# A change to a kernel

A Trainium2 kernel in raw Bass for eight cores. Each change is traced through the code before it is run; then its result is given, and at the end why.

## The inputs

From the reference program:

~~~python
kernel_name = 'mk_adj_resnorm_d1_adj_r2_4d41e1'
_drawn_inputs = setup_inputs
def setup_inputs(seed: int=0):
    np.random.seed(seed)
    _w = jnp.asarray
    def _rec_inputs():
        import jax
        import jax.numpy as jnp
        _gk = jax.random.key(seed)
        x = -0.003407 + 1.001 * jax.random.normal(jax.random.fold_in(_gk, 1), (64, 128, 64), jnp.float32)
        _w = (1.0 + jnp.arange(128, dtype=jnp.float32)) ** (-0.5)
        _w = _w / _w.mean()
        _pij = jnp.clip(0.125 * _w[:, None] * _w[None, :], 0.0, 1.0)
        _a = jax.random.uniform(jax.random.fold_in(_gk, 2), (64, 128, 128)) < _pij
        _a = jnp.logical_or(_a, jnp.swapaxes(_a, -1, -2))
        _a = jnp.logical_or(_a, jnp.eye(128, dtype=bool))
        _af = _a.astype(jnp.float32)
        _af = _af * jax.random.uniform(jax.random.fold_in(_gk, 3), (64, 128, 128), jnp.float32, 0.05, 0.999994)
        adj = _af
        return (x, adj)
    x, adj = _rec_inputs()
    def _L0_gnn_setup():
        import jax, jax.numpy as jnp
        import numpy as np
        B, N, F_IN, H = (4, 256, 64, 128)
        key = jax.random.key(seed)
        ks = jax.random.split(key, 14)
        s = lambda fan_in: 1.0 / np.sqrt(fan_in)
        inp = {'x': jax.random.normal(ks[0], (B, N, F_IN), dtype=jnp.float32), 'adj': jax.random.uniform(ks[1], (B, N, N), dtype=jnp.float32), 'skip_conn': 0, 'W_e1': jax.random.uniform(ks[2], (2 * F_IN, H), minval=-s(2 * F_IN), maxval=s(2 * F_IN)), 'b_e1': jax.random.uniform(ks[3], (H,), minval=-s(2 * F_IN), maxval=s(2 * F_IN)), 'W_e2': jax.random.uniform(ks[4], (H, H), minval=-s(H), maxval=s(H)), 'b_e2': jax.random.uniform(ks[5], (H,), minval=-s(H), maxval=s(H)), 'W_n1': jax.random.uniform(ks[6], (H, H), minval=-s(H), maxval=s(H)), 'b_n1': jax.random.uniform(ks[7], (H,), minval=-s(H), maxval=s(H)), 'W_n2': jax.random.uniform(ks[8], (H, H), minval=-s(H), maxval=s(H)), 'b_n2': jax.random.uniform(ks[9], (H,), minval=-s(H), maxval=s(H)), 'W_out': jax.random.uniform(ks[10], (F_IN + H, F_IN), minval=-s(F_IN + H), maxval=s(F_IN + H)), 'b_out': jax.random.uniform(ks[11], (F_IN + H,), minval=-s(F_IN + H), maxval=s(F_IN + H))[:F_IN]}
        return inp
    _L0_gnn_all = _L0_gnn_setup()
    _L0_gnn_in = {k: v for k, v in _L0_gnn_all.items() if k in ('W_e1', 'b_e1', 'W_e2', 'b_e2', 'W_n1', 'b_n1', 'W_n2', 'b_n2', 'W_out', 'b_out')}
    del _L0_gnn_all
    return {'x': x, 'adj': adj, 'L0_gnn_W_e1': _L0_gnn_in['W_e1'], 'L0_gnn_b_e1': _L0_gnn_in['b_e1'], 'L0_gnn_W_e2': _L0_gnn_in['W_e2'], 'L0_gnn_b_e2': _L0_gnn_in['b_e2'], 'L0_gnn_W_n1': _L0_gnn_in['W_n1'], 'L0_gnn_b_n1': _L0_gnn_in['b_n1'], 'L0_gnn_W_n2': _L0_gnn_in['W_n2'], 'L0_gnn_b_n2': _L0_gnn_in['b_n2'], 'L0_gnn_W_out': _L0_gnn_in['W_out'], 'L0_gnn_b_out': _L0_gnn_in['b_out']}
def setup_inputs(seed=0):
    import zlib
    import numpy as np
    out = dict(_drawn_inputs(seed))
    spreads = {}
    factors = {'L0_gnn_b_e1': 4.353, 'L0_gnn_b_n1': 8.0, 'L0_gnn_b_n2': 3.846}
    for name, (base, spread) in spreads.items():
        noise = np.random.default_rng([zlib.crc32(name.encode()), seed]).standard_normal(out[name].shape)
        drawn = base * np.exp(spread * noise) if base else spread * noise
        out[name] = jnp.asarray(drawn.astype(out[name].dtype))
    for name, factor in factors.items():
        out[name] = (out[name] * factor).astype(out[name].dtype)
    return out
~~~

## The kernel

This version passes the check below.

~~~python
from contextlib import ExitStack
import concourse.bass as bass
from concourse import mybir
ALU = mybir.AluOpType
ACT = mybir.ActivationFunctionType
F32 = mybir.dt.float32
BF16 = mybir.dt.bfloat16
CORES = 8
TJ = 8
BANK = 512
Z_RING = 3
Y_RING = 5
P_RING = 3
A_RING = 6
CHUNK = 4
FIRST_TILES = 8
WIDE = (1, 3, 5, 7, 9, 11, 13)
LAST_WIDE = (1, 3, 5, 7, 9, 11, 13)
DIRECT = ()
FIRST_Y = 3
WARM_UP = 4
DMA = 16
LN_EPS = 1e-5
GROUPS = ((0, 1), (2, 3), (4, 5), (6,), (7,))
PARTS = ((1, 5), (5, 8))
PE_EARLY = (6, 9, 16, 18, 24)
ACT_EARLY = ((0, 3), (0, 4), (1, 0), (1, 1), (1, 5))
PE_NODE = (4, 7, 10)
ACT_BIAS, ACT_PREP, ACT_NODE, ACT_ROOT = (0, 6), (1, 2), (2, 4), 5
DVE_NORM = (26, 27, 28, 29, 30)
def build_gnn(nc, x_ones, adj_t, adj_n, adj_first, pack, edge_pack, node_pack, out_pack, out):
    K, B, N = x_ones.shape
    F = K - 1
    H = edge_pack.shape[0]
    TILES = N // TJ
    PAIRS = TILES // 2
    ALL = TILES * B
    CHUNKS = ALL // CHUNK
    HALF = BANK // N
    assert N == 128 and H == 128 and TJ == 2 * HALF and CHUNK == 4 and TILES % CHUNK == 0
    assert sum(GROUPS, ()) == tuple(range(B)) and all(len(g) <= 2 for g in GROUPS)
    with ExitStack() as ctx:
        def sb(name, shape, dt=F32):
            return ctx.enter_context(nc.sbuf_tensor(name, shape, dt))
        def ps(name, shape):
            return ctx.enter_context(nc.psum_tensor(name, shape, F32))
        def sem(name):
            return ctx.enter_context(nc.semaphore(name))
        first_pack = sb("first_pack", [K, 2 * H + N])
        w_v, w_u = first_pack[:, 0:H], first_pack[:, H:2 * H]
        first_x = first_pack[:, 2 * H:2 * H + N]
        edge_sb = sb("edge_sb", [H, H + 1])
        w_e2, b_e2 = edge_sb[:, 0:H], edge_sb[:, H:H + 1]
        node_sb = sb("node_sb", [H, 2 * H + F + 2])
        w_n1, w_n2 = node_sb[:, 0:H], node_sb[:, H:2 * H]
        w_out_h = node_sb[:, 2 * H:2 * H + F]
        b_n1, b_n2 = node_sb[:, 2 * H + F:2 * H + F + 1], node_sb[:, 2 * H + F + 1:2 * H + F + 2]
        out_sb = sb("out_sb", [K, 2 * F])
        w_out_x, eye = out_sb[:, 0:F], out_sb[:, F:2 * F]
        neg_b_e2 = sb("neg_b_e2", [H, 1])
        mean_x = sb("mean_x", [K, 1])
        mean_h = sb("mean_h", [H, 1])
        spare_x = sb("spare_x", [K, F])
        spare_h = sb("spare_h", [H, F])
        x_sb = sb("x_sb", [K, B, N])
        adj_nat = sb("adj_nat", [N, B, N])
        adj_wide = sb("adj_wide", [H, A_RING, CHUNK, TJ, N])
        first_vu = sb("first_vu", [H, 2, N])
        v = sb("v", [H, B, N])
        u = sb("u", [H, B, N])
        b_wide = sb("b_wide", [H, N])
        b_rows = sb("b_rows", [N, H])
        agg = sb("agg", [H, B, N])
        y_ring = sb("y_ring", [H, Y_RING, 2 * TJ, N])
        prod = sb("prod", [H, P_RING, TJ, N])
        node1 = sb("node1", [H, 2 * N])
        node2 = sb("node2", [H, 2 * N])
        squares = sb("squares", [N, 2, F])
        total = sb("total", [N, 2])
        var4 = sb("var4", [N, 2])
        inv2 = sb("inv2", [N, 2])
        std = sb("std", [N, 2])
        rstd = sb("rstd", [N, 2])
        quarter_eps = sb("quarter_eps", [N, 1])
        y_out = sb("y_out", [N, 2, 2, F])
        root_in = sb("root_in", [N, 1])
        zeros = sb("zeros", [H, BANK], BF16)
        z_ps = ps("z_ps", [H, Z_RING, TJ, N])
        act_bank = ps("act_bank", [H, BANK])
        first_ps = act_bank[:, 0:2 * N]
        wide_sums = act_bank[:, 2 * N:4 * N].rearrange("p (s n) -> p s n", s=2)
        node_bank = ps("node_bank", [H, BANK])
        node_ps = node_bank[:, 0:2 * N]
        dev_ps = node_bank[:, 2 * N:2 * N + 2 * F]
        std2 = node_bank[:, 2 * N + 2 * F:2 * N + 2 * F + 2]
        first_pack_in = sem("first_pack_in")
        edge_pack_in = sem("edge_pack_in")
        node_pack_in = sem("node_pack_in")
        out_pack_in = sem("out_pack_in")
        x_in = sem("x_in")
        adj_nat_in = sem("adj_nat_in")
        neg_b_set = sem("neg_b_set")
        root_in_set = sem("root_in_set")
        zeros_set = sem("zeros_set")
        eps_set = sem("eps_set")
        tile_in = [sem(f"tile_in_{t}") for t in range(FIRST_TILES)]
        half_in = [sem(f"half_in_{k}") for k in range(2 * A_RING - FIRST_TILES // 2)]
        adj_in = [sem(f"adj_in_{s}") for s in range(A_RING)]
        vu_done = sem("vu_done")
        first_saved = sem("first_saved")
        early_mm = sem("early_mm")
        early_saved = sem("early_saved")
        b_wide_set = sem("b_wide_set")
        first_y_dve = sem("first_y_dve")
        first_y_act = sem("first_y_act")
        y_sum = sem("y_sum")
        y_ready = sem("y_ready")
        z_ready = sem("z_ready")
        z_free = sem("z_free")
        wide_summed = sem("wide_summed")
        wide_saved = sem("wide_saved")
        eye_added = sem("eye_added")
        means_done = sem("means_done")
        out_weights_set = sem("out_weights_set")
        node_mm = sem("node_mm")
        node_act = sem("node_act")
        squared = sem("squared")
        root_done = sem("root_done")
        norm_step = sem("norm_step")
        stored = [sem(f"stored_{s}") for s in range(2)]
        NORM = len(DVE_NORM)
        LAST = len(GROUPS) - 1
        ends = {group[-1] + 1: g for g, group in enumerate(GROUPS)}
        def wide(tile):
            return tile % TILES in (LAST_WIDE if tile // TILES == B - 1 else WIDE)
        def direct(pair):
            return pair > 2 and pair % PAIRS in DIRECT
        def relus(pair):
            return sum(not direct(n) for n in range(1, pair + 1))
        def wides(tile):
            return sum(wide(n) for n in range(tile + 1))
        def freed(tile, half):
            before = sum(1 if wide(n) else 2 for n in range(tile))
            return before + (1 if wide(tile) else half + 1)
        def vu_saves(b):
            return 0 if b == 0 else 2 if b < PARTS[1][0] else 4
        def v_of(b):
            return v[:, b, :] if b else first_vu[:, 0, :]
        def u_of(b):
            return u[:, b, :] if b else first_vu[:, 1, :]
        def flat(a):
            return a.rearrange("p b n -> p (b n)")
        block = ctx.enter_context(nc.Block())
        @block.sync
        def _(sp):
            def first_tile(t):
                dst = adj_wide[:, t // CHUNK, t % CHUNK].rearrange("p j i -> p (j i)")
                sp.dma_start(dst, adj_first[t]).then_inc(tile_in[t], DMA)
            def first_half(k):
                t = FIRST_TILES + 2 * k
                src = adj_t[t // TILES, t % TILES * TJ:(t % TILES + 2) * TJ, :].rearrange("j i -> (j i)")
                dst = adj_wide[:, t // CHUNK, t % CHUNK:t % CHUNK + 2].rearrange("p t j i -> p (t j i)")
                sp.dma_start(dst, src.partition_broadcast(H)).then_inc(half_in[k], DMA)
            def adj_chunk(c):
                sp.wait_ge(z_free, freed((c - A_RING) * CHUNK + CHUNK - 1, 1))
                b, q = divmod(c, TILES // CHUNK)
                src = adj_t[b, q * CHUNK * TJ:(q + 1) * CHUNK * TJ, :].rearrange("j i -> (j i)")
                sp.dma_start(adj_wide[:, c % A_RING].rearrange("p t j i -> p (t j i)"),
                             src.partition_broadcast(H)).then_inc(adj_in[c % A_RING], DMA)
            def store(g):
                first, size = GROUPS[g][0], len(GROUPS[g])
                sp.wait_ge(norm_step, NORM * (g + 1))
                sp.dma_start(out[first:first + size].rearrange("b n f -> n b f"), y_out[:, g % 2, 0:size, :]
                             ).then_inc(stored[g % 2], DMA)
            sp.dma_start(first_pack[:], pack).then_inc(first_pack_in, DMA)
            for t in range(5):
                first_tile(t)
            sp.dma_start(x_sb[:], x_ones).then_inc(x_in, DMA)
            for t in range(5, FIRST_TILES):
                first_tile(t)
            for k in range(len(half_in)):
                first_half(k)
                if k == 1:
                    sp.dma_start(node_sb[:], node_pack).then_inc(node_pack_in, DMA)
                    sp.dma_start(out_sb[:], out_pack).then_inc(out_pack_in, DMA)
                if k == 3:
                    sp.dma_start(adj_nat[:], adj_n).then_inc(adj_nat_in, DMA)
            for c in range(A_RING, CHUNKS):
                adj_chunk(c)
                if c == 19:
                    store(0)
                if c == 27:
                    store(1)
            for g in range(2, LAST + 1):
                store(g)
            sp.wait_ge(stored[0], DMA * (LAST // 2 + 1))
            sp.wait_ge(stored[1], DMA * ((LAST + 1) // 2))
        @block.gpsimd
        def _(pool):
            for pair in range(FIRST_Y // 2, PAIRS * B):
                b, p = divmod(pair, PAIRS)
                if pair == FIRST_Y // 2:
                    pool.wait_ge(first_saved, 1)
                if b and p == 0:
                    pool.wait_ge(early_saved, vu_saves(b))
                if pair >= Y_RING:
                    pool.wait_ge(z_ready, 4 * (pair - Y_RING + 1))
                lo, at = max(0, FIRST_Y - 2 * pair) * TJ, p * 2 * TJ
                y = y_ring[:, pair % Y_RING, lo:, :]
                shape = [H, 2 * TJ - lo, N]
                if direct(pair):
                    for n in range(2 * TJ):
                        ins = nc.gpsimd.tensor_scalar(y[:, n, :], v_of(b), u_of(b)[:, at + n:at + n + 1], 0.0,
                                                      ALU.add, ALU.max)
                    ins.then_inc(y_sum, 1)
                else:
                    each_v = v_of(b).unsqueeze(1).broadcast_to(shape)
                    each_u = u_of(b)[:, at + lo:at + 2 * TJ].unsqueeze(2).broadcast_to(shape)
                    nc.gpsimd.tensor_tensor(y, each_v, each_u, ALU.add).then_inc(y_sum, 1)
                if pair == PAIRS + 1:
                    pool.wait_ge(out_pack_in, DMA)
                    nc.gpsimd.tensor_tensor(w_out_x, w_out_x, eye, ALU.add).then_inc(eye_added, 1)
        @block.scalar
        def _(act):
            act.dma_start(edge_sb[:], edge_pack).then_inc(edge_pack_in, DMA)
            act.wait_ge(root_in_set, 1)
            nc.scalar.activation(root_in[:], root_in[:], ACT.Sqrt)
            def first_y(tile):
                for n in range(TJ):
                    j = tile * TJ + n
                    ins = nc.scalar.activation(y_ring[:, tile // 2, tile % 2 * TJ + n, :], first_vu[:, 0, :],
                                               ACT.Relu, bias=first_vu[:, 1, j:j + 1])
                    if n % HALF == HALF - 1:
                        ins.then_inc(first_y_act, 1)
            def save_early(k):
                act.wait_ge(early_mm, k + 1)
                if k == 4:
                    nc.scalar.activation(b_rows[:], node_bank[:, 0:H], ACT.Copy).then_inc(early_saved, 1)
                    return
                lo, hi = PARTS[k // 2]
                dst = flat((u if k % 2 else v)[:, lo:hi])
                nc.scalar.activation(dst, node_bank[:, 0:(hi - lo) * N], ACT.Copy).then_inc(early_saved, 1)
            def relu_y(pair):
                act.wait_ge(y_sum, pair + 1 - FIRST_Y // 2)
                slot = y_ring[:, pair % Y_RING, max(0, FIRST_Y - 2 * pair) * TJ:, :]
                nc.scalar.activation(slot, slot, ACT.Relu).then_inc(y_ready, 1)
            def sum_wide(tile):
                b, t = divmod(tile, TILES)
                act.wait_ge(z_free, freed(tile, 1))
                for n in range(TJ):
                    p = prod[:, (wides(tile) - 1) % P_RING, n, :]
                    if b == B - 1:
                        to = agg[:, b, t * TJ + n:t * TJ + n + 1]
                    else:
                        to = wide_sums[:, b % 2, t * TJ + n:t * TJ + n + 1]
                    ins = nc.scalar.activation(p, p, ACT.Copy, accum_out=to)
                ins.then_inc(wide_summed, 1)
            def save_wide(b):
                act.wait_ge(wide_summed, wides(TILES * (b + 1) - 1))
                step, count = WIDE[1] - WIDE[0], len(WIDE)
                assert WIDE == tuple(range(WIDE[0], WIDE[-1] + 1, step))
                pieces = [a.rearrange("p (t n) -> p t n", n=TJ)[:, WIDE[0]:WIDE[-1] + 1:step, :]
                          for a in (agg[:, b, :], wide_sums[:, b % 2, :])]
                nc.scalar.activation(pieces[0], pieces[1], ACT.Copy).then_inc(wide_saved, 1)
            def spread_bias():
                act.wait_ge(zeros_set, 1)
                act.wait_ge(edge_pack_in, DMA)
                nc.scalar.activation(b_wide[:], zeros[:, 0:N], ACT.Identity, bias=b_e2).then_inc(b_wide_set, 1)
            def prepare():
                act.wait_ge(node_pack_in, DMA)
                nc.scalar.activation(spare_h[:], w_out_h, ACT.Copy, scale=-1.0 / F, accum_out=mean_h[:]
                                     ).then_inc(means_done, 1)
                act.wait_ge(eye_added, 1)
                nc.scalar.activation(spare_x[:], w_out_x, ACT.Copy, scale=-1.0 / F, accum_out=mean_x[:]
                                     ).then_inc(means_done, 1)
                act.wait_ge(means_done, 2)
                nc.scalar.activation(w_out_h, w_out_h, ACT.Identity, bias=mean_h[:]).then_inc(out_weights_set, 1)
                nc.scalar.activation(w_out_x, w_out_x, ACT.Identity, bias=mean_x[:]).then_inc(out_weights_set, 1)
            def node_relu(g, layer):
                dst, bias = ((node1, b_n1), (node2, b_n2))[layer]
                cols = len(GROUPS[g]) * N
                act.wait_ge(node_mm, 3 * g + layer + 1)
                nc.scalar.activation(dst[:, 0:cols], node_ps[:, 0:cols], ACT.Relu, bias=bias
                                     ).then_inc(node_act, 1)
            def root(g):
                size = len(GROUPS[g])
                act.wait_ge(node_mm, 3 * g + 3)
                if g:
                    act.wait_ge(norm_step, NORM * g)
                for k in range(size):
                    ins = nc.scalar.activation(squares[:, k, :], dev_ps[:, k * F:(k + 1) * F], ACT.Square,
                                               accum_out=total[:, k:k + 1])
                ins.then_inc(squared, 1)
                act.wait_ge(squared, g + 1)
                act.wait_ge(eps_set, 1)
                nc.scalar.activation(std2[:, 0:size], total[:, 0:size], ACT.Sqrt, bias=quarter_eps[:],
                                     scale=0.25 / F).then_inc(root_done, 1)
            act.wait_ge(vu_done, 1)
            nc.scalar.activation(first_vu[:].rearrange("p s n -> p (s n)"), first_ps, ACT.Copy
                                 ).then_inc(first_saved, 1)
            act.wait_ge(first_saved, 1)
            for tile in range(1, FIRST_Y):
                first_y(tile)
            relu_y(FIRST_Y // 2)
            for b in range(B):
                for p in range(PAIRS):
                    pair = PAIRS * b + p
                    if pair + 2 < PAIRS * B and not direct(pair + 2):
                        relu_y(pair + 2)
                    if b and p == 0:
                        save_wide(b - 1)
                    if b in ends and p in ACT_NODE:
                        node_relu(ends[b], ACT_NODE.index(p))
                    if b in ends and p == ACT_ROOT:
                        root(ends[b])
                    if (b, p) in ACT_EARLY:
                        save_early(ACT_EARLY.index((b, p)))
                    if (b, p) == ACT_BIAS:
                        spread_bias()
                    if (b, p) == ACT_PREP:
                        prepare()
                    for tile in (2 * pair, 2 * pair + 1):
                        if wide(tile):
                            sum_wide(tile)
            node_relu(LAST, 0)
            node_relu(LAST, 1)
            root(LAST)
        @block.vector
        def _(dve):
            nc.vector.memset(root_in[:], 1.0).then_inc(root_in_set, 1)
            nc.vector.memset(zeros[:], 0.0).then_inc(zeros_set, 1)
            nc.vector.memset(quarter_eps[:], 0.25 * LN_EPS).then_inc(eps_set, 1)
            dve.wait_ge(first_saved, 1)
            for n in range(TJ):
                ins = nc.vector.tensor_scalar(y_ring[:, 0, n, :], first_ps[:, 0:N], first_vu[:, 1, n:n + 1], 0.0,
                                              ALU.add, ALU.max)
                if n % HALF == HALF - 1:
                    ins.then_inc(first_y_dve, 1)
            dve.wait_ge(edge_pack_in, DMA)
            nc.vector.tensor_scalar(neg_b_e2[:], b_e2, -1.0, None, ALU.mult).then_inc(neg_b_set, 1)
            dve.wait_ge(neg_b_set, 1)
            def adj_landed(tile):
                c = tile // CHUNK
                if tile < FIRST_TILES:
                    dve.wait_ge(tile_in[tile], DMA)
                elif c < A_RING:
                    if tile % 2 == 0:
                        dve.wait_ge(half_in[(tile - FIRST_TILES) // 2], DMA)
                elif tile % CHUNK == 0:
                    dve.wait_ge(adj_in[c % A_RING], DMA * (c // A_RING))
            def adj_of(tile):
                return adj_wide[:, tile // CHUNK % A_RING, tile % CHUNK]
            def narrow_half(tile, half):
                b, t = divmod(tile, TILES)
                dve.wait_ge(z_ready, 2 * tile + half + 1)
                for n in range(half * HALF, (half + 1) * HALF):
                    j = t * TJ + n
                    e = z_ps[:, tile % Z_RING, n, :]
                    ins = nc.vector.scalar_tensor_tensor(
                        out=e, in0=e, scalar=neg_b_e2[:], in1=adj_of(tile)[:, n, :], op0=ALU.max,
                        op1=ALU.mult, accum_out=agg[:, b, j:j + 1])
                ins.then_inc(z_free, 1)
            def wide_whole(tile):
                dve.wait_ge(z_ready, 2 * tile + 2)
                if wides(tile) > P_RING:
                    dve.wait_ge(wide_summed, wides(tile) - P_RING)
                nc.vector.scalar_tensor_tensor(
                    out=prod[:, (wides(tile) - 1) % P_RING], in0=z_ps[:, tile % Z_RING], scalar=neg_b_e2[:],
                    in1=adj_of(tile), op0=ALU.max, op1=ALU.mult).then_inc(z_free, 1)
            def norm(g, step):
                size = len(GROUPS[g])
                if step == 0:
                    dve.wait_ge(squared, g + 1)
                    for k in range(size):
                        ins = nc.vector.tensor_scalar(var4[:, k:k + 1], total[:, k:k + 1], 0.25 / F, 0.25 * LN_EPS,
                                                      ALU.mult, ALU.add)
                if step == 1:
                    dve.wait_ge(root_done, g + 1)
                    ins = nc.vector.reciprocal(inv2[:, 0:size], std2[:, 0:size])
                if step == 2:
                    dve.wait_ge(norm_step, NORM * g + 2)
                    for k in range(size):
                        ins = nc.vector.scalar_tensor_tensor(
                            out=std[:, k:k + 1], in0=var4[:, k:k + 1], scalar=inv2[:, k:k + 1],
                            in1=std2[:, k:k + 1], op0=ALU.mult, op1=ALU.add)
                if step == 3:
                    dve.wait_ge(norm_step, NORM * g + 3)
                    ins = nc.vector.reciprocal(rstd[:, 0:size], std[:, 0:size])
                if step == 4:
                    dve.wait_ge(norm_step, NORM * g + 4)
                    if g >= 2:
                        dve.wait_ge(stored[g % 2], DMA * (g // 2))
                    for k in range(size):
                        ins = nc.vector.tensor_scalar(y_out[:, g % 2, k, :], dev_ps[:, k * F:(k + 1) * F],
                                                      rstd[:, k:k + 1], None, ALU.mult)
                ins.then_inc(norm_step, 1)
            for b in range(B):
                for t in range(TILES):
                    tile = TILES * b + t
                    adj_landed(tile)
                    for half in range(2):
                        if not wide(tile):
                            narrow_half(tile, half)
                        elif half == 1:
                            wide_whole(tile)
                        for step, at in enumerate(DVE_NORM):
                            if b in ends and at == 2 * t + half:
                                norm(ends[b], step)
            for step in range(NORM):
                norm(LAST, step)
        @block.tensor
        def _(pe):
            def first_products():
                pe.wait_ge(first_pack_in, DMA)
                nc.tensor.matmul(first_ps[:, 0:N], w_v, first_x, start=True, stop=True)
                nc.tensor.matmul(first_ps[:, N:2 * N], w_u, first_x, start=True, stop=True).then_inc(vu_done, 1)
            def early_product(k):
                if k == 0:
                    pe.wait_ge(x_in, DMA)
                else:
                    pe.wait_ge(early_saved, k)
                if k == 4:
                    pe.wait_ge(node_pack_in, DMA)
                    pe.wait_ge(b_wide_set, 1)
                    nc.tensor.matmul(node_bank[:, 0:H], b_wide[:], w_n1, start=True, stop=True).then_inc(early_mm, 1)
                    return
                lo, hi = PARTS[k // 2]
                nc.tensor.matmul(node_bank[:, 0:(hi - lo) * N], w_u if k % 2 else w_v, flat(x_sb[:, lo:hi]),
                                 start=True, stop=True).then_inc(early_mm, 1)
            def z_half(tile, half):
                pair = tile // 2
                if tile == 0:
                    pe.wait_ge(first_y_dve, half + 1)
                elif tile < FIRST_Y:
                    pe.wait_ge(first_y_act, 2 * (tile - 1) + half + 1)
                elif half == 0 and (tile % 2 == 0 or tile == FIRST_Y):
                    if direct(pair):
                        pe.wait_ge(y_sum, pair + 1 - FIRST_Y // 2)
                    else:
                        pe.wait_ge(y_ready, relus(pair))
                if tile >= Z_RING:
                    pe.wait_ge(z_free, freed(tile - Z_RING, half))
                at = tile % 2 * TJ + half * HALF
                y = y_ring[:, pair % Y_RING, at:at + HALF, :].rearrange("p j i -> p (j i)")
                z = z_ps[:, tile % Z_RING, half * HALF:(half + 1) * HALF, :].rearrange("p j i -> p (j i)")
                nc.tensor.matmul(z, w_e2, y, start=True, stop=True).then_inc(z_ready, 1)
            def node_product(g, layer):
                first, size = GROUPS[g][0], len(GROUPS[g])
                cols = size * N
                if layer == 0:
                    if g == 0:
                        pe.wait_ge(node_pack_in, DMA)
                        pe.wait_ge(early_saved, 5)
                        pe.wait_ge(adj_nat_in, DMA)
                    else:
                        pe.wait_ge(norm_step, NORM * g)
                    nc.tensor.matmul(node_ps[:, 0:cols], b_rows[:], flat(adj_nat[:, first:first + size]), start=True,
                                     stop=False)
                    pe.wait_ge(z_free, freed(TILES * (GROUPS[g][-1] + 1) - 1, 1))
                    if g == LAST:
                        pe.wait_ge(wide_summed, wides(ALL - 1))
                    else:
                        pe.wait_ge(wide_saved, GROUPS[g][-1] + 1)
                    nc.tensor.matmul(node_ps[:, 0:cols], w_n1, flat(agg[:, first:first + size]), start=False,
                                     stop=True).then_inc(node_mm, 1)
                if layer == 1:
                    pe.wait_ge(node_act, 2 * g + 1)
                    nc.tensor.matmul(node_ps[:, 0:cols], w_n2, node1[:, 0:cols], start=True, stop=True
                                     ).then_inc(node_mm, 1)
                if layer == 2:
                    if g == 0:
                        pe.wait_ge(out_weights_set, 2)
                    pe.wait_ge(node_act, 2 * g + 2)
                    for k, b in enumerate(GROUPS[g]):
                        dev = dev_ps[:, k * F:(k + 1) * F]
                        nc.tensor.matmul(dev, x_sb[:, b, :], w_out_x, start=True, stop=False)
                        mm = nc.tensor.matmul(dev, node2[:, k * N:(k + 1) * N], w_out_h, start=False, stop=True)
                    mm.then_inc(node_mm, 1)
            first_products()
            pe.wait_ge(zeros_set, 1)
            for _ in range(WARM_UP):
                nc.tensor.matmul(z_ps[:, 0, 0:HALF, :].rearrange("p j i -> p (j i)"), zeros[:, 0:H], zeros[:],
                                 start=True, stop=True)
            pe.wait_ge(edge_pack_in, DMA)
            for b in range(B):
                for t in range(TILES):
                    tile = TILES * b + t
                    for half in range(2):
                        z_half(tile, half)
                    if tile in PE_EARLY:
                        early_product(PE_EARLY.index(tile))
                    if b in ends and t in PE_NODE:
                        node_product(ends[b], PE_NODE.index(t))
            for layer in range(3):
                node_product(LAST, layer)
def kernel(x, adj, L0_gnn_W_e1, L0_gnn_b_e1, L0_gnn_W_e2, L0_gnn_b_e2, L0_gnn_W_n1, L0_gnn_b_n1,
           L0_gnn_W_n2, L0_gnn_b_n2, L0_gnn_W_out, L0_gnn_b_out):
    import numpy as np
    import concourse.bacc as bacc
    from concourse.bass_utils import run_bass_kernel_spmd
    def laid(a):
        return np.ascontiguousarray(a)
    def column(a):
        return laid(np.asarray(a).reshape(-1, 1))
    def row(a):
        return laid(np.asarray(a).reshape(1, -1))
    x, adj = np.asarray(x), np.asarray(adj)
    features, hidden = x.shape[2], np.asarray(L0_gnn_W_e2).shape[0]
    x_t, adj_t, adj_n = x.transpose(2, 0, 1), adj.transpose(0, 2, 1), adj.transpose(1, 0, 2)
    x_ones = np.concatenate([x_t, np.ones((1,) + x_t.shape[1:], x.dtype)])
    w_e1 = np.asarray(L0_gnn_W_e1)
    for_v = np.concatenate([w_e1[features:], np.zeros((1, hidden), w_e1.dtype)])
    for_u = np.concatenate([w_e1[:features], row(L0_gnn_b_e1)])
    edge_pack = np.concatenate([np.asarray(L0_gnn_W_e2), column(L0_gnn_b_e2)], axis=1)
    w_out, b_out = np.asarray(L0_gnn_W_out), row(L0_gnn_b_out)
    node_pack = np.concatenate([np.asarray(L0_gnn_W_n1), np.asarray(L0_gnn_W_n2), w_out[features:],
                                column(L0_gnn_b_n1), column(L0_gnn_b_n2)], axis=1)
    eye = np.concatenate([np.eye(features, dtype=x.dtype), np.zeros((1, features), x.dtype)])
    out_pack = np.concatenate([np.concatenate([w_out[:features], b_out]), eye], axis=1)
    weights = {"edge_pack": laid(edge_pack), "node_pack": laid(node_pack), "out_pack": laid(out_pack)}
    per_core = x.shape[0] // CORES
    in_maps = []
    for core in range(CORES):
        mine = slice(core * per_core, (core + 1) * per_core)
        pack = np.concatenate([for_v, for_u, x_ones[:, core * per_core]], axis=1)
        first_rows = adj_t[core * per_core, 0:FIRST_TILES * TJ].reshape(FIRST_TILES, 1, -1)
        adj_first = np.broadcast_to(first_rows, (FIRST_TILES, hidden, first_rows.shape[2]))
        in_maps.append({"x_ones": laid(x_ones[:, mine]), "adj_t": laid(adj_t[mine]), "adj_n": laid(adj_n[:, mine]),
                        "adj_first": laid(adj_first), "pack": laid(pack), **weights})
    nc = bacc.Bacc("TRN2", target_bir_lowering=False, num_devices=1)
    args = [nc.dram_tensor(name, a.shape, mybir.dt.from_np(a.dtype), kind="ExternalInput").ap()
            for name, a in in_maps[0].items()]
    out = nc.dram_tensor("out", (per_core,) + x.shape[1:], F32, kind="ExternalOutput").ap()
    build_gnn(nc, *args, out)
    result = run_bass_kernel_spmd(nc, in_maps, core_ids=list(range(CORES)))
    return np.concatenate([core["out"] for core in result.results], axis=0)
~~~

## The check

Each version is built for the chip and then run in the instruction-level simulator with its race detector on. The run must end, and the outputs must be finite and agree with the reference within bounds. A version can fail by a data race, a semaphore race, a deadlock, NaN or inf, wrong values, a read of memory that it has not written, or a refusal by the build. The simulator fills memory that was never written with NaN and refuses most reads of bytes that still belong to an earlier tile.

## Change 1, to the kernel above

~~~diff
--- before.py
+++ after.py
@@ -10,14 +10,14 @@
 BANK = 512
 Z_RING = 3
 Y_RING = 5
-P_RING = 3
-A_RING = 6
-CHUNK = 4
+P_RING = 4
+A_RING = 12
+CHUNK = 2
 FIRST_TILES = 8
-WIDE = (1, 3, 5, 7, 9, 11, 13)
-LAST_WIDE = (1, 3, 5, 7, 9, 11, 13)
-DIRECT = ()
+WIDE = ((1, 3, 5, 7, 9, 11, 13), (1, 3, 5, 7, 9, 11, 13), (3, 5, 7, 9, 11, 13), (1, 3, 5, 7, 9, 11, 13),
+        (3, 5, 7, 9, 11, 13), (1, 3, 5, 7, 9, 11, 13), (3, 5, 7, 9, 11, 13), (3, 5, 7, 9, 11, 13))
 FIRST_Y = 3
+RELU_LEAD = (2, 3, 5)
 WARM_UP = 4
 DMA = 16
 LN_EPS = 1e-5
@@ -25,9 +25,9 @@
 PARTS = ((1, 5), (5, 8))
 PE_EARLY = (6, 9, 16, 18, 24)
 ACT_EARLY = ((0, 3), (0, 4), (1, 0), (1, 1), (1, 5))
-PE_NODE = (4, 7, 10)
-ACT_BIAS, ACT_PREP, ACT_NODE, ACT_ROOT = (0, 6), (1, 2), (2, 4), 5
-DVE_NORM = (26, 27, 28, 29, 30)
+PE_NODE = (4, 9, 13)
+ACT_BIAS, ACT_PREP, ACT_NODE, ACT_ROOT = (0, 6), (1, 2), (2, 4), 6
+DVE_NORM = (29, 30, 30, 31, 31)
 def build_gnn(nc, x_ones, adj_t, adj_n, adj_first, pack, edge_pack, node_pack, out_pack, out):
     K, B, N = x_ones.shape
     F = K - 1
@@ -37,7 +37,7 @@
     ALL = TILES * B
     CHUNKS = ALL // CHUNK
     HALF = BANK // N
-    assert N == 128 and H == 128 and TJ == 2 * HALF and CHUNK == 4 and TILES % CHUNK == 0
+    assert N == 128 and H == 128 and TJ == 2 * HALF and TILES % CHUNK == 0 and FIRST_TILES % CHUNK == 0
     assert sum(GROUPS, ()) == tuple(range(B)) and all(len(g) <= 2 for g in GROUPS)
     with ExitStack() as ctx:
         def sb(name, shape, dt=F32):
@@ -90,9 +90,6 @@
         first_ps = act_bank[:, 0:2 * N]
         wide_sums = act_bank[:, 2 * N:4 * N].rearrange("p (s n) -> p s n", s=2)
         node_bank = ps("node_bank", [H, BANK])
-        node_ps = node_bank[:, 0:2 * N]
-        dev_ps = node_bank[:, 2 * N:2 * N + 2 * F]
-        std2 = node_bank[:, 2 * N + 2 * F:2 * N + 2 * F + 2]
         first_pack_in = sem("first_pack_in")
         edge_pack_in = sem("edge_pack_in")
         node_pack_in = sem("node_pack_in")
@@ -104,7 +101,6 @@
         zeros_set = sem("zeros_set")
         eps_set = sem("eps_set")
         tile_in = [sem(f"tile_in_{t}") for t in range(FIRST_TILES)]
-        half_in = [sem(f"half_in_{k}") for k in range(2 * A_RING - FIRST_TILES // 2)]
         adj_in = [sem(f"adj_in_{s}") for s in range(A_RING)]
         vu_done = sem("vu_done")
         first_saved = sem("first_saved")
@@ -132,11 +128,15 @@
         LAST = len(GROUPS) - 1
         ends = {group[-1] + 1: g for g, group in enumerate(GROUPS)}
         def wide(tile):
-            return tile % TILES in (LAST_WIDE if tile // TILES == B - 1 else WIDE)
-        def direct(pair):
-            return pair > 2 and pair % PAIRS in DIRECT
-        def relus(pair):
-            return sum(not direct(n) for n in range(1, pair + 1))
+            return tile % TILES in WIDE[tile // TILES]
+        def relu_lead(pair):
+            return min(RELU_LEAD[pair] if pair < len(RELU_LEAD) else pair + 3, PAIRS * B - 1)
+        def node_ps(g):
+            return (act_bank if g == LAST else node_bank)[:, 0:2 * N]
+        def dev_ps(g):
+            return (act_bank if g == LAST else node_bank)[:, 2 * N:2 * N + 2 * F]
+        def std2(g):
+            return (act_bank if g == LAST else node_bank)[:, 2 * N + 2 * F:2 * N + 2 * F + 2]
         def wides(tile):
             return sum(wide(n) for n in range(tile + 1))
         def freed(tile, half):
@@ -156,13 +156,9 @@
             def first_tile(t):
                 dst = adj_wide[:, t // CHUNK, t % CHUNK].rearrange("p j i -> p (j i)")
                 sp.dma_start(dst, adj_first[t]).then_inc(tile_in[t], DMA)
-            def first_half(k):
-                t = FIRST_TILES + 2 * k
-                src = adj_t[t // TILES, t % TILES * TJ:(t % TILES + 2) * TJ, :].rearrange("j i -> (j i)")
-                dst = adj_wide[:, t // CHUNK, t % CHUNK:t % CHUNK + 2].rearrange("p t j i -> p (t j i)")
-                sp.dma_start(dst, src.partition_broadcast(H)).then_inc(half_in[k], DMA)
             def adj_chunk(c):
-                sp.wait_ge(z_free, freed((c - A_RING) * CHUNK + CHUNK - 1, 1))
+                if c >= A_RING:
+                    sp.wait_ge(z_free, freed((c - A_RING) * CHUNK + CHUNK - 1, 1))
                 b, q = divmod(c, TILES // CHUNK)
                 src = adj_t[b, q * CHUNK * TJ:(q + 1) * CHUNK * TJ, :].rearrange("j i -> (j i)")
                 sp.dma_start(adj_wide[:, c % A_RING].rearrange("p t j i -> p (t j i)"),
@@ -178,18 +174,16 @@
             sp.dma_start(x_sb[:], x_ones).then_inc(x_in, DMA)
             for t in range(5, FIRST_TILES):
                 first_tile(t)
-            for k in range(len(half_in)):
-                first_half(k)
-                if k == 1:
+            for c in range(FIRST_TILES // CHUNK, CHUNKS):
+                adj_chunk(c)
+                if c == 8:
                     sp.dma_start(node_sb[:], node_pack).then_inc(node_pack_in, DMA)
                     sp.dma_start(out_sb[:], out_pack).then_inc(out_pack_in, DMA)
-                if k == 3:
+                if c == 14:
                     sp.dma_start(adj_nat[:], adj_n).then_inc(adj_nat_in, DMA)
-            for c in range(A_RING, CHUNKS):
-                adj_chunk(c)
-                if c == 19:
+                if c == 40:
                     store(0)
-                if c == 27:
+                if c == 56:
                     store(1)
             for g in range(2, LAST + 1):
                 store(g)
@@ -208,23 +202,17 @@
                 lo, at = max(0, FIRST_Y - 2 * pair) * TJ, p * 2 * TJ
                 y = y_ring[:, pair % Y_RING, lo:, :]
                 shape = [H, 2 * TJ - lo, N]
-                if direct(pair):
-                    for n in range(2 * TJ):
-                        ins = nc.gpsimd.tensor_scalar(y[:, n, :], v_of(b), u_of(b)[:, at + n:at + n + 1], 0.0,
-                                                      ALU.add, ALU.max)
-                    ins.then_inc(y_sum, 1)
-                else:
-                    each_v = v_of(b).unsqueeze(1).broadcast_to(shape)
-                    each_u = u_of(b)[:, at + lo:at + 2 * TJ].unsqueeze(2).broadcast_to(shape)
-                    nc.gpsimd.tensor_tensor(y, each_v, each_u, ALU.add).then_inc(y_sum, 1)
+                each_v = v_of(b).unsqueeze(1).broadcast_to(shape)
+                each_u = u_of(b)[:, at + lo:at + 2 * TJ].unsqueeze(2).broadcast_to(shape)
+                nc.gpsimd.tensor_tensor(y, each_v, each_u, ALU.add).then_inc(y_sum, 1)
                 if pair == PAIRS + 1:
                     pool.wait_ge(out_pack_in, DMA)
                     nc.gpsimd.tensor_tensor(w_out_x, w_out_x, eye, ALU.add).then_inc(eye_added, 1)
         @block.scalar
         def _(act):
-            act.dma_start(edge_sb[:], edge_pack).then_inc(edge_pack_in, DMA)
             act.wait_ge(root_in_set, 1)
             nc.scalar.activation(root_in[:], root_in[:], ACT.Sqrt)
+            act.dma_start(edge_sb[:], edge_pack).then_inc(edge_pack_in, DMA)
             def first_y(tile):
                 for n in range(TJ):
                     j = tile * TJ + n
@@ -249,17 +237,14 @@
                 act.wait_ge(z_free, freed(tile, 1))
                 for n in range(TJ):
                     p = prod[:, (wides(tile) - 1) % P_RING, n, :]
-                    if b == B - 1:
-                        to = agg[:, b, t * TJ + n:t * TJ + n + 1]
-                    else:
-                        to = wide_sums[:, b % 2, t * TJ + n:t * TJ + n + 1]
+                    to = wide_sums[:, b % 2, t * TJ + n:t * TJ + n + 1]
                     ins = nc.scalar.activation(p, p, ACT.Copy, accum_out=to)
                 ins.then_inc(wide_summed, 1)
             def save_wide(b):
                 act.wait_ge(wide_summed, wides(TILES * (b + 1) - 1))
-                step, count = WIDE[1] - WIDE[0], len(WIDE)
-                assert WIDE == tuple(range(WIDE[0], WIDE[-1] + 1, step))
-                pieces = [a.rearrange("p (t n) -> p t n", n=TJ)[:, WIDE[0]:WIDE[-1] + 1:step, :]
+                tiles = WIDE[b]
+                assert tiles == tuple(range(tiles[0], tiles[-1] + 1, 2))
+                pieces = [a.rearrange("p (t n) -> p t n", n=TJ)[:, tiles[0]:tiles[-1] + 1:2, :]
                           for a in (agg[:, b, :], wide_sums[:, b % 2, :])]
                 nc.scalar.activation(pieces[0], pieces[1], ACT.Copy).then_inc(wide_saved, 1)
             def spread_bias():
@@ -280,7 +265,7 @@
                 dst, bias = ((node1, b_n1), (node2, b_n2))[layer]
                 cols = len(GROUPS[g]) * N
                 act.wait_ge(node_mm, 3 * g + layer + 1)
-                nc.scalar.activation(dst[:, 0:cols], node_ps[:, 0:cols], ACT.Relu, bias=bias
+                nc.scalar.activation(dst[:, 0:cols], node_ps(g)[:, 0:cols], ACT.Relu, bias=bias
                                      ).then_inc(node_act, 1)
             def root(g):
                 size = len(GROUPS[g])
@@ -288,12 +273,12 @@
                 if g:
                     act.wait_ge(norm_step, NORM * g)
                 for k in range(size):
-                    ins = nc.scalar.activation(squares[:, k, :], dev_ps[:, k * F:(k + 1) * F], ACT.Square,
+                    ins = nc.scalar.activation(squares[:, k, :], dev_ps(g)[:, k * F:(k + 1) * F], ACT.Square,
                                                accum_out=total[:, k:k + 1])
                 ins.then_inc(squared, 1)
                 act.wait_ge(squared, g + 1)
                 act.wait_ge(eps_set, 1)
-                nc.scalar.activation(std2[:, 0:size], total[:, 0:size], ACT.Sqrt, bias=quarter_eps[:],
+                nc.scalar.activation(std2(g)[:, 0:size], total[:, 0:size], ACT.Sqrt, bias=quarter_eps[:],
                                      scale=0.25 / F).then_inc(root_done, 1)
             act.wait_ge(vu_done, 1)
             nc.scalar.activation(first_vu[:].rearrange("p s n -> p (s n)"), first_ps, ACT.Copy
@@ -305,8 +290,8 @@
             for b in range(B):
                 for p in range(PAIRS):
                     pair = PAIRS * b + p
-                    if pair + 2 < PAIRS * B and not direct(pair + 2):
-                        relu_y(pair + 2)
+                    for n in range(relu_lead(pair - 1) + 1 if pair else FIRST_Y // 2 + 1, relu_lead(pair) + 1):
+                        relu_y(n)
                     if b and p == 0:
                         save_wide(b - 1)
                     if b in ends and p in ACT_NODE:
@@ -322,6 +307,7 @@
                     for tile in (2 * pair, 2 * pair + 1):
                         if wide(tile):
                             sum_wide(tile)
+            save_wide(B - 1)
             node_relu(LAST, 0)
             node_relu(LAST, 1)
             root(LAST)
@@ -343,17 +329,17 @@
                 c = tile // CHUNK
                 if tile < FIRST_TILES:
                     dve.wait_ge(tile_in[tile], DMA)
-                elif c < A_RING:
-                    if tile % 2 == 0:
-                        dve.wait_ge(half_in[(tile - FIRST_TILES) // 2], DMA)
                 elif tile % CHUNK == 0:
-                    dve.wait_ge(adj_in[c % A_RING], DMA * (c // A_RING))
+                    dve.wait_ge(adj_in[c % A_RING], DMA * (c // A_RING + (c % A_RING >= FIRST_TILES // CHUNK)))
             def adj_of(tile):
                 return adj_wide[:, tile // CHUNK % A_RING, tile % CHUNK]
             def narrow_half(tile, half):
                 b, t = divmod(tile, TILES)
-                dve.wait_ge(z_ready, 2 * tile + half + 1)
                 for n in range(half * HALF, (half + 1) * HALF):
+                    if n % HALF == 0:
+                        dve.wait_ge(z_ready, 2 * tile + half + 1)
+                    if tile == ALL - 1 and n == TJ - 2:
+                        dve.wait_ge(z_ready, 2 * ALL + 1)
                     j = t * TJ + n
                     e = z_ps[:, tile % Z_RING, n, :]
                     ins = nc.vector.scalar_tensor_tensor(
@@ -376,13 +362,13 @@
                                                       ALU.mult, ALU.add)
                 if step == 1:
                     dve.wait_ge(root_done, g + 1)
-                    ins = nc.vector.reciprocal(inv2[:, 0:size], std2[:, 0:size])
+                    ins = nc.vector.reciprocal(inv2[:, 0:size], std2(g)[:, 0:size])
                 if step == 2:
                     dve.wait_ge(norm_step, NORM * g + 2)
                     for k in range(size):
                         ins = nc.vector.scalar_tensor_tensor(
                             out=std[:, k:k + 1], in0=var4[:, k:k + 1], scalar=inv2[:, k:k + 1],
-                            in1=std2[:, k:k + 1], op0=ALU.mult, op1=ALU.add)
+                            in1=std2(g)[:, k:k + 1], op0=ALU.mult, op1=ALU.add)
                 if step == 3:
                     dve.wait_ge(norm_step, NORM * g + 3)
                     ins = nc.vector.reciprocal(rstd[:, 0:size], std[:, 0:size])
@@ -391,7 +377,7 @@
                     if g >= 2:
                         dve.wait_ge(stored[g % 2], DMA * (g // 2))
                     for k in range(size):
-                        ins = nc.vector.tensor_scalar(y_out[:, g % 2, k, :], dev_ps[:, k * F:(k + 1) * F],
+                        ins = nc.vector.tensor_scalar(y_out[:, g % 2, k, :], dev_ps(g)[:, k * F:(k + 1) * F],
                                                       rstd[:, k:k + 1], None, ALU.mult)
                 ins.then_inc(norm_step, 1)
             for b in range(B):
@@ -404,10 +390,11 @@
                         elif half == 1:
                             wide_whole(tile)
                         for step, at in enumerate(DVE_NORM):
-                            if b in ends and at == 2 * t + half:
+                            if b in ends and ends[b] < LAST - 1 and at == 2 * t + half:
                                 norm(ends[b], step)
-            for step in range(NORM):
-                norm(LAST, step)
+            for g in (LAST - 1, LAST):
+                for step in range(NORM):
+                    norm(g, step)
         @block.tensor
         def _(pe):
             def first_products():
@@ -434,16 +421,18 @@
                 elif tile < FIRST_Y:
                     pe.wait_ge(first_y_act, 2 * (tile - 1) + half + 1)
                 elif half == 0 and (tile % 2 == 0 or tile == FIRST_Y):
-                    if direct(pair):
-                        pe.wait_ge(y_sum, pair + 1 - FIRST_Y // 2)
-                    else:
-                        pe.wait_ge(y_ready, relus(pair))
+                    pe.wait_ge(y_ready, pair + 1 - FIRST_Y // 2)
                 if tile >= Z_RING:
                     pe.wait_ge(z_free, freed(tile - Z_RING, half))
                 at = tile % 2 * TJ + half * HALF
                 y = y_ring[:, pair % Y_RING, at:at + HALF, :].rearrange("p j i -> p (j i)")
                 z = z_ps[:, tile % Z_RING, half * HALF:(half + 1) * HALF, :].rearrange("p j i -> p (j i)")
-                nc.tensor.matmul(z, w_e2, y, start=True, stop=True).then_inc(z_ready, 1)
+                parts = 2 if tile == ALL - 1 and half == 1 else 1
+                for k in range(parts):
+                    some = slice(k * BANK // parts, (k + 1) * BANK // parts)
+                    nc.tensor.matmul(z[:, some], w_e2, y[:, some], start=True, stop=True).then_inc(z_ready, 1)
+            def out_x_product(g, k, b):
+                nc.tensor.matmul(dev_ps(g)[:, k * F:(k + 1) * F], x_sb[:, b, :], w_out_x, start=True, stop=False)
             def node_product(g, layer):
                 first, size = GROUPS[g][0], len(GROUPS[g])
                 cols = size * N
@@ -452,29 +441,30 @@
                         pe.wait_ge(node_pack_in, DMA)
                         pe.wait_ge(early_saved, 5)
                         pe.wait_ge(adj_nat_in, DMA)
+                    elif g < LAST:
+                        pe.wait_ge(norm_step, NORM * g)
                     else:
-                        pe.wait_ge(norm_step, NORM * g)
-                    nc.tensor.matmul(node_ps[:, 0:cols], b_rows[:], flat(adj_nat[:, first:first + size]), start=True,
+                        pe.wait_ge(wide_saved, B)
+                        for k, b in enumerate(GROUPS[g]):
+                            out_x_product(g, k, b)
+                    nc.tensor.matmul(node_ps(g)[:, 0:cols], b_rows[:], flat(adj_nat[:, first:first + size]), start=True,
                                      stop=False)
                     pe.wait_ge(z_free, freed(TILES * (GROUPS[g][-1] + 1) - 1, 1))
-                    if g == LAST:
-                        pe.wait_ge(wide_summed, wides(ALL - 1))
-                    else:
-                        pe.wait_ge(wide_saved, GROUPS[g][-1] + 1)
-                    nc.tensor.matmul(node_ps[:, 0:cols], w_n1, flat(agg[:, first:first + size]), start=False,
+                    pe.wait_ge(wide_saved, GROUPS[g][-1] + 1)
+                    nc.tensor.matmul(node_ps(g)[:, 0:cols], w_n1, flat(agg[:, first:first + size]), start=False,
                                      stop=True).then_inc(node_mm, 1)
                 if layer == 1:
                     pe.wait_ge(node_act, 2 * g + 1)
-                    nc.tensor.matmul(node_ps[:, 0:cols], w_n2, node1[:, 0:cols], start=True, stop=True
+                    nc.tensor.matmul(node_ps(g)[:, 0:cols], w_n2, node1[:, 0:cols], start=True, stop=True
                                      ).then_inc(node_mm, 1)
                 if layer == 2:
                     if g == 0:
                         pe.wait_ge(out_weights_set, 2)
                     pe.wait_ge(node_act, 2 * g + 2)
                     for k, b in enumerate(GROUPS[g]):
-                        dev = dev_ps[:, k * F:(k + 1) * F]
-                        nc.tensor.matmul(dev, x_sb[:, b, :], w_out_x, start=True, stop=False)
-                        mm = nc.tensor.matmul(dev, node2[:, k * N:(k + 1) * N], w_out_h, start=False, stop=True)
+                        if g < LAST:
+                            out_x_product(g, k, b)
+                        mm = nc.tensor.matmul(dev_ps(g)[:, k * F:(k + 1) * F], node2[:, k * N:(k + 1) * N], w_out_h, start=False, stop=True)
                     mm.then_inc(node_mm, 1)
             first_products()
             pe.wait_ge(zeros_set, 1)
~~~

### Trace

1. The diff in order.
   - Constants: `P_RING` 4, `A_RING` 12, `CHUNK` 2, `WIDE` per batch, `RELU_LEAD`, and new `PE_NODE`, `ACT_ROOT`, `DVE_NORM`.
   - `node_ps`, `dev_ps` and `std2` become functions: `act_bank` for the last group, `node_bank` otherwise.
   - `half_in` and `DIRECT` go; `adj_in` covers every chunk from 4 on.
   - The edge DMA moves behind the Sqrt on ACT.
   - `sum_wide` always targets `wide_sums`, with a final `save_wide(B - 1)`.
   - `relu_y` runs three pairs ahead.
   - Norms of groups 3 and 4 run after the DVE tile loop.
   - The last half tile's matmul is split in two, with an extra `z_ready` increment and wait.
   - For the last group, `out_x_product` moves before the node products.

2. Adjacency ring. Chunks 0..3 are the eight `tile_in` tiles, and chunk 4 is the first on `adj_in[4]`. The DVE wait is `c // A_RING + (c % A_RING >= 4)`. Chunk 4 gives 1, chunk 12 (slot 0, first increment) gives 1, chunk 16 (slot 4, second) gives 2, and chunk 63 (slot 3) gives 5, being the loads 15, 27, 39, 51, 63. A reload of a slot waits for `z_free` of the chunk twelve earlier, so no two DMAs share a semaphore in flight.

3. SP blocking. `store(0)` after c=40 needs `norm_step` 5, which DVE gives at tile 47. Chunks up to 40 carry tiles up to 81. `store(1)` after c=56 needs 10, given at tile 79, with tiles up to 113 already loaded. `adj_nat` follows c=14, which needs only tile 5 freed. SP does not block these.

4. Relu lead. ACT pair 0 does relu 2, pair 1 does 3, pair 2 does 4 and 5, pair 3 does 6. Relu of pair+3 needs the pool's pair+3, which waits for `z_ready` of pair-2. That needs z only two pairs back, whose wide sums ACT has already issued. Pool pair 8 waits for `early_saved` 2, done by ACT at pair 4; relu 8 comes at pair 5. PE waits for `y_ready` `pair + 1 - 1`, equal to the old `relus(pair)` with `DIRECT` empty.

5. Node schedule. For b=2, PE layer 2 comes after tile t=13, and ACT's root at p=6 sits before `sum_wide(13)`. PE's tile 13 needs `z_free` of tile 10, which DVE gives without that sum. DVE's step 1 at position 30 is t=15, later than wide tile 13, whose product DVE can write since `P_RING` is 4. No cycle appears. For group 3, PE waits `norm_step` 15, reached at b=6.

6. Tail. ACT's `root(3)` runs in batch 7 and DVE's `norm(3)` after the loop. ACT's `root(4)` waits for `norm_step` 20, so `total` and `squares` are safe. PE's last group no longer waits for `norm_step`, but writes `act_bank`, while `norm(3)` reads `node_bank`. `wide_sums` has been read, since PE waits `wide_saved` 8. DVE's reads of `first_ps` ended long before.

7. Wide columns. `save_wide(b)` copies `tiles[0]..tiles[-1]` in steps of 2, matching `WIDE[b]`. Slot `b % 2` is reused two batches later, after ACT's own save. The unwritten columns of `wide_sums` are not copied. `prod` grows by 4 KiB; the adjacency ring stays at 98304 bytes.

8. The split matmul. `z_ps` is three tiles of 8x128 fp32, so each half (four rows of 128, 512 fp32, 2 KiB) is one bank. For tile 127, half 1, PE issues columns 0:256 then 256:512 of the same bank, each with `.then_inc(z_ready, 1)`. `z_ready` reaches 256 with the first part and 257 with the second. DVE waits `2 * tile + half + 1` = 256 and runs n=4 and n=5, reading z and writing `out=e` into that bank. Only at n=6 does it wait for 257. The bytes are covered: rows 4,5 are the first part and 6,7 the second.

9. Is the bank covered? After the first part's increment, PE's second matmul has no wait before it, and DVE's n=4 has none for it. PE writes and DVE reads and writes the same bank on all 128 partitions, unordered. The Trainium skill's PSUM page says the collision rule goes by bank and quadrant, disjoint columns included, and that a colliding engine write is mostly dropped. Elsewhere the code always has a wait between two engines on one bank: the `z_free` waits are per half, and `norm_step` guards `node_bank` although columns differ. Here the wait at 256 deliberately lets them overlap. This is an unordered bank conflict.

10. The last group's accumulation. PE issues `out_x_product` (start=True) into `act_bank` 256:320, then `node_ps(g)` with start=True into 0:128 of the same bank, again in layer 1, and finally the `w_out_h` product with start=False into 256:320. The Trainium skill's PSUM page states that a first matmul clears the written bits of the whole 2 KiB bank on the quadrants it writes. All four quadrants are written, so the dev columns' bits are clear and the last matmul overwrites `x @ w_out_x`. Batch 7 of each core would lose its residual term. The old order put both dev matmuls next to each other.

11. Weighing. Two faults stand. The lost accumulation is certain on any schedule where the bits are cleared per bank. The conflict at tile 127 comes earlier and is also unordered on every schedule, since no semaphore separates PE's second part from DVE's n=4; a detector working by bank would stop there. If it works by bytes, the forecast would move to the lost accumulation. The first failure expected is the bank conflict.

Verdict before the run: it fails with a data race (chance of passing: 22 in 100).

### Result

The version failed with a data race.

~~~text
PsumBankConflict: PSUM bank conflict (core 0): DVE READ(z_ps) and the earlier PE WRITE(z_ps) both use PSUM bank 3, partitions 0-31, and nothing orders them: the earlier instruction is PE instruction #294 and engine DVE is only synchronized with PE instructions through #293.
Prior Instruction I-2736 :  PE Matmult out=[dt.float32@z_ps_set+1792:[[3072, 128], [1, 256]]] in=[dt.float32@y_ring_set+7936:[[10240, 128], [1, 256]], dt.float32@edge_sb_set:[[129, 128], [1, 128]]] start_tensor_calc=True stop_tensor_calc=True tile_size=(128, 128) tile_position=(0, 0)  update:S[z_ready]++1
Current Instruction I-2062 : DVE TensorScalarPtr wait:S[z_ready]>=256 out=[dt.float32@z_ps_set+1536:[[3072, 128], [1, 128]], dt.float32@agg_set+1020:[[1024, 128], [1, 1]]] in=[dt.float32@z_ps_set+1536:[[3072, 128], [1, 128]], dt.float32@neg_b_e2_set:[[1, 128], [1, 1]], dt.float32@adj_wide_set+7680:[[24576, 128], [1, 128]]] op0=AluOpType.max reverse0=False op1=AluOpType.mult reverse1=False apply_transpose=False is_tensor_scalar_addr=False is_scalar_tensor_tensor=True is_tensor_tensor_scan=False negate_second_output=False 
~~~

## Trying a fix

Step 9 found this: PE #294 writes z_ps columns 256:512 of tile 127 in bank 3, while DVE's z_ready>=256 covers only #293. The second part needs another bank. Step 10's bank-wide clearing also loses the last residual, so dev_ps(LAST) moves out of act_bank.

~~~diff
--- before.py
+++ after.py
@@ -135,5 +135,7 @@
             return (act_bank if g == LAST else node_bank)[:, 0:2 * N]
         def dev_ps(g):
-            return (act_bank if g == LAST else node_bank)[:, 2 * N:2 * N + 2 * F]
+            if g == LAST:
+                return z_ps[:, (ALL - 3) % Z_RING, 0, 0:2 * F]
+            return node_bank[:, 2 * N:2 * N + 2 * F]
         def std2(g):
             return (act_bank if g == LAST else node_bank)[:, 2 * N + 2 * F:2 * N + 2 * F + 2]
@@ -342,5 +344,5 @@
                         dve.wait_ge(z_ready, 2 * ALL + 1)
                     j = t * TJ + n
-                    e = z_ps[:, tile % Z_RING, n, :]
+                    e = z_ps[:, (tile + (tile == ALL - 1 and n >= TJ - 2)) % Z_RING, n, :]
                     ins = nc.vector.scalar_tensor_tensor(
                         out=e, in0=e, scalar=neg_b_e2[:], in1=adj_of(tile)[:, n, :], op0=ALU.max,
@@ -431,4 +433,7 @@
                 for k in range(parts):
                     some = slice(k * BANK // parts, (k + 1) * BANK // parts)
+                    if k:
+                        pe.wait_ge(z_free, freed(tile + 1 - Z_RING, 1))
+                        z = z_ps[:, (tile + 1) % Z_RING, half * HALF:(half + 1) * HALF, :].rearrange("p j i -> p (j i)")
                     nc.tensor.matmul(z[:, some], w_e2, y[:, some], start=True, stop=True).then_inc(z_ready, 1)
             def out_x_product(g, k, b):
~~~

Slot 2 last held tile 125. The new z_free wait frees its second bank for rows 6 and 7, and wide_saved 8 frees its first bank for the residual. The node products no longer clear that accumulation's bits. No count changes and no memory is added. The remaining risk is a further hazard in the changed schedule, or a detector that misses the order from DVE through ACT to PE. Chance of passing: 85 in 100.

The patched version passed the check.

The run confirms that the patched version meets the check, though it was not run on a chip. The patch cures both faults and keeps the split. In return, the second part now also waits for tile 125's `z_free`. A plainer mend, waiting for 257 before `n=4`, would lose the overlap. No run tested the `dev_ps` hunk alone, so the need for it is not proven by a run.

## Why change 1 failed

The deciding rule is on the Trainium skill's PSUM page: accesses by two engines must be kept apart by bank and quadrant, even where their columns are disjoint. Before the change, one matmul filled the whole half before its single `z_ready` increment, so DVE's wait covered every PE write to that bank.

A chip would be exposed too (not run). By that page, overlapping accesses raise `PSUM_COLLISION`, reads return wrong data and most colliding DVE writes are dropped, even at disjoint columns.

The trace in hindsight. Steps 8 and 9 decided it, and both hold. The result settles step 11's doubt: the detector works by bank, since the byte ranges do not overlap. Step 10's second fault was not reached in the failing run. By the skill's PSUM page it is real: the `node_ps(g)` matmuls with `start=True` clear the written bits of `act_bank` between the two dev matmuls. The patched version does not have it, because `dev_ps(LAST)` lies in the first bank of `z_ps` slot 2, apart from `node_ps`.

To carry over. When one matmul is split so that a reader can start on the first part, check that the parts lie in different PSUM banks or in different 32-partition quadrants, or let the reader wait for every part in its bank and quadrant, or let the later part wait until the reader has finished with the first, as the `z_free` waits do for a reused bank; disjoint columns under separate semaphore counts do not keep PE and DVE apart.
